# A change to a kernel

A Trainium2 kernel in raw Bass. Each change is traced through the code before it is run; then its result is given, and at the end why.

## The inputs

From the reference program:

~~~python
kernel_name = 'mk_xattn_ffn_d1_seqx_r4_38bf6c'
~~~

The reference program's inputs, by name, type and shape:

~~~text
x: float32 [4, 1024, 256]
ctx_1024: float32 [4, 154, 256]
L0_xattn_Wq: float32 [256, 256]
L0_xattn_Wk: float32 [256, 256]
L0_xattn_Wv: float32 [256, 256]
L0_xattn_Wp: float32 [256, 256]
L0_xattn_bp: float32 [256]
L0_xattn_ln_g: float32 [16]
L0_xattn_ln_b: float32 [16]
L0_ffn_W_gate_router: float32 [256, 8]
L0_ffn_expert_bias: float32 [8]
L0_ffn_Wg: float32 [8, 256, 192]
L0_ffn_Wu: float32 [8, 256, 192]
L0_ffn_Wd: float32 [8, 192, 256]
L0_ffn_Wg_s: float32 [256, 192]
L0_ffn_Wu_s: float32 [256, 192]
L0_ffn_Wd_s: float32 [192, 256]
~~~

## The kernel

This version passes the check below. Parts that the changes do not touch are left out, as marked.

~~~python
from contextlib import ExitStack
import concourse.bass as bass
from concourse import mybir
from concourse.bass import ds
import numpy as np
F32 = mybir.dt.float32
F16 = mybir.dt.float16
I32 = mybir.dt.int32
ALU = mybir.AluOpType
ACT = mybir.ActivationFunctionType
AX = mybir.AxisListType.X
P = 128
B, N, D = 4, 1024, 256
M, H, HD = 154, 16, 16
KC = D // P
GH = 4
G = H // GH
GW = GH * HD
W = -(-GH * M // P)
VC = HD + 1
STEPS = B * G
TT = 2
TILES = B * N // P
E, F = 8, 192
FC = 2
FP = F // FC
SLOTS = 2 * TILES + E
ROW = D + 2
SCALE = 8.0 / HD
EPS = 1e-5
GUARD = 64.0
PV_LAG, O_LAG, Q_LEAD = 1, 6, 4
SEGMENTS = [(-4, 1, "q"), (-2, 1, "q"), (0, 1, "sqp"), (2, 2, "sqp"), (6, 1, "sqpo"), (8, 2, "sqpo"), (12, 2, "spo"), (16, 1, "po"),
            (18, 2, "o")]
G_LAG, H_LAG, D_LAG = 1, 2, 3
SORTED = SLOTS * P
NOWHERE = 1 << 15
BIG = 1e30
CT = 4
def segments(eng, body):
    for first, pairs, kinds in SEGMENTS:
        if pairs == 1:
            for p in range(2):
                body(first + p, p, kinds)
        else:
            with eng.Fori(0, pairs) as i:
                for p in range(2):
                    body(2 * i + (first + p), p, kinds)
def ffn_steps(eng, tiles, body):
    def peeled(j):
        body(j, j % 2, lambda lag: 0 <= j - lag < tiles)
    for j in range(4):
        peeled(j)
    with eng.Fori(2, tiles // 2) as i:
        for p in range(2):
            body(2 * i + p, p, lambda lag: True)
    for j in range(tiles, tiles + 4):
        peeled(j)
def works(kind, s, kinds):
    if kind not in kinds:
        return False
    return not (isinstance(s, int) and kind == "p" and not 0 <= s - PV_LAG < STEPS)
def build(nc, x, xT, ctx2T, wq, wkv, wp, bp, ln_g, ln_b, centre, ident, ident16, mask, maskT, wr, wgu, wd, wgu_s, wd_s, e_bias, tri_c, rev_c, tok_c, tst_c, fill_c,
          x2_rows, x2_cols, sorted_rows, y_rows, out):
    ctx = ExitStack()
    with ctx:
        def sb(name, shape, dt=F32):
            return ctx.enter_context(nc.sbuf_tensor(name, shape, dt))
        def ps(name, shape, dt=F32):
            return ctx.enter_context(nc.psum_tensor(name, shape, dt))
        def sem(name):
            return ctx.enter_context(nc.semaphore(name))
        id32 = sb("id32", [P, P])
# ... lines 74 to 86 left out
        KB = sb("KB", [P, STEPS, W, 2, P], F16)
        VB = sb("VB", [P, STEPS, W, GH * VC])
        x_in = sb("x_in", [P, 2, KC, TT * P])
        X1 = sb("X1", [P, TILES, D])
# ... lines 91 to 93 left out
        sq = sb("sq", [P, TT * D])
# ... lines 95 to 109 left out
        rec = sb("rec", [P, 2, 4 * GH])
        Oat = sb("Oat", [P, 2 * N // P, D])
        c_x = Oat[:, :, :].rearrange("p t r -> p (t r)")[:, 0:KC * B * 2 * M].rearrange("p (k b m) -> p k b m", k=KC, b=B)
        OS = sb("OS", [P, 2, TT, D])
        OT = sb("OT", [P, TT * D])
# ... lines 115 to 118 left out
        LG = sb("LG", [P, TILES, E])
        oln = sb("oln", [P, TT])
        orr = sb("orr", [P, TT])
        def views(memory, *shapes):
            at, out_ = 0, []
            for shape in shapes:
                n_ = int(np.prod(shape))
                v_ = memory[:, at:at + n_]
                if len(shape) == 2:
                    v_ = v_.rearrange("p (a b) -> p a b", a=shape[0])
                if len(shape) == 3:
                    v_ = v_.rearrange("p (a b c) -> p a b c", a=shape[0], b=shape[1])
                out_.append(v_)
                at += n_
            return out_
        probs = Pb[:, :, :, :].rearrange("p a c n -> p (a c n)")
        wgu_sb, wd_sb = views(probs, (KC, E, 2 * F), (FC, E, D))
        ya, = views(probs, (2, 2 * CT, D))
        keys = KB[:, :, :, :, :].rearrange("p a b c d -> p (a b c d)").bitcast(F32)
        XR, wgus_sb = views(keys, (TILES, ROW), (KC, 2 * F))
        vals = VB[:, :, :, :].rearrange("p a b c -> p (a b c)")
        (tri, ones, ebias, rev, tokens, tstart, ex, sc, sbias, cand, oh1, oh2, cum_a, cum_b, slot, small, etf, wts, pos_f, etile, pos,
         wide) = views(vals, (P,), (P,), (E,), (E,), (TILES,), (SLOTS,), *[(TILES, E)] * 9, (16, TILES), (SLOTS,), (2, TILES),
                       (2, TILES), (SLOTS,), (2, TILES), (SLOTS, E))
        etile = etile.bitcast(I32)
        pos = pos.bitcast(I32)
        qmem = qT[:, :, :, :].rearrange("p a g n -> p (a g n)").bitcast(F32)
        wds_sb, x_row, x_col, act_g, h_in, h_col = views(qmem, (FC, D), (2, ROW), (2, D), (2, F), (2, F), (2, D))
        y_out = sq[:, :].rearrange("p (a d) -> p a d", a=2)
        dest_f = rec[:, 0, :]
        dest = rec[:, 1, :].bitcast(I32)
        empty = OS[:, 0, :, :].rearrange("p t d -> p (t d)")[:, 0:ROW]
        bankS = [ps(f"bankS{i}", [P, N]) for i in range(2)]
        bankO = [ps(f"bankO{i}", [P, 512]) for i in range(2)]
        bankQ = ps("bankQ", [P, 512])
        bankR = ps("bankR", [P, 512])
        c_in = sem("c_in")
        x_rows = sem("x_rows")
# ... lines 157 to 212 left out
        kinds_ = ("s", "e")
        f_ld = {k: [sem(f"{k}_ld{i}") for i in range(2)] for k in kinds_}
        f_xt, f_xc, f_gu, f_si, f_h, f_ht, f_hc, f_y, f_yd = (
            {k: sem(f"{k}_{n_}") for k in kinds_} for n_ in ("xt", "xc", "gu", "si", "h", "ht", "hc", "y", "yd"))
        e_dst = sem("e_dst")
        e_chain = sem("e_chain")
        y_st = [sem("y_st0"), sem("y_st1")]
        c_ld = [sem("c_ld0"), sem("c_ld1")]
        c_half = sem("c_half")
        c_sum = sem("c_sum")
        o_st = [sem("o_st0"), sem("o_st1")]
        block = ctx.enter_context(nc.Block())
        N_CONST = 13
        def aside(eng):
            eng.sem_inc(aside_n[eng.engine], 1)
        starts = [(c * P) % M for c in range(W)]
        @block.sync
        def _(sp):
            for dst, src in (
                (cen[:], centre.rearrange("(k p) n -> p k n", p=P)),
                (wq_raw[:], wq.rearrange("(k p) n -> p k n", p=P)),
# ... lines 234 to 241 left out
            ):
                sp.dma_start(dst, src).then_inc(c_in, 16)
            for b in range(B):
                sp.dma_start(X1[:, b * 8:(b + 1) * 8, :],
                             x[b * N:(b + 1) * N, :].rearrange("(t p) d -> p t d", p=P)).then_inc(x_rows, 16)
            def outputs_in(n, p):
                sp.wait_ge(pv_norm, min(2 * n + 8, 2 * STEPS) if isinstance(n, int) else 2 * n + 8)
                aside(sp)
                if not isinstance(n, int) or n >= 2:
                    sp.wait_ge(ot_ready, n - 1)
                aside(sp)
                sp.dma_start(OS[:, p, :, :], Oat[:, ds((2 * n) % 16, TT), :]).then_inc(os_ld[p], 16)
            def store(m, p):
                sp.wait_ge(x2_ready, m + 1)
                aside(sp)
                sp.dma_start(x2_rows.rearrange("(t p) d -> p t d", p=P)[:, ds(2 * m, TT), :], X2[:, p, :, :]).then_inc(x2_st[p], 16)
                sp.wait_ge(x2t_sb, m + 1)
                aside(sp)
                sp.dma_start(x2_cols[ds(m, 1), :, :].rearrange("o p t -> p (o t)"), X2T[:, p, :]).then_inc(x2t_st[p], 16)
            outputs_in(0, 0)
            for m in range(2):
# ... lines 263 to 275 left out
            for dst, src in ((tri, tri_c[0]), (ones, tri_c[1]), (ebias, e_bias.partition_broadcast(P)), (rev, rev_c), (tokens, tok_c),
                             (tstart, tst_c)):
                sp.dma_start(dst, src).then_inc(r_in, 16)
            for dst, src in ((wgus_sb, wgu_s.rearrange("(k p) f -> p k f", p=P)), (wds_sb[0:FP], wd_s.rearrange("(k p) d -> p k d", p=FP))):
                sp.dma_start(dst, src).then_inc(w_in, 16)
            for k in range(KC):
                sp.dma_start(wgu_sb[:, k], wgu[k * P:(k + 1) * P]).then_inc(w_in, 16)
            for k in range(FC):
                sp.dma_start(wd_sb[0:FP, k], wd[k * FP:(k + 1) * FP]).then_inc(w_in, 16)
            for p in range(2):
                sp.wait_ge(x2_st[p], 8 * STEPS)
                sp.wait_ge(x2t_st[p], 8 * STEPS)
            sp.dma_start(XR[:, :, 0:D], x2_rows.rearrange("(t p) d -> p t d", p=P)).then_inc(xr_in, 16)
            def load_shared(j, p, has):
                if has(0):
                    if not isinstance(j, int) or j >= 2:
                        sp.wait_ge(f_gu["s"], j - 1)
                    aside(sp)
                    src = x2_cols[ds(j // 2, 1), :, p * D:(p + 1) * D] if isinstance(j, int) else x2_cols[ds(j // 2, 1), :, p * D:(p + 1) * D]
                    sp.dma_start(x_col[:, p], src.rearrange("o p t -> p (o t)")).then_inc(f_ld["s"][p], 16)
            ffn_steps(sp, TILES, load_shared)
            for i in range(4):
                sp.wait_ge(scat[i], 16 * (2 * TILES // 4))
            def load_rows(j, p, has):
                if has(0):
                    if not isinstance(j, int) or j >= 2:
                        sp.wait_ge(f_xt["e"], j - 1)
                        sp.wait_ge(e_dst, j - 1)
                    aside(sp)
                    sp.dma_start(x_row[:, p], sorted_rows[ds(j, 1), :, :].rearrange("o p r -> p (o r)")).then_inc(f_ld["e"][p], 16)
            ffn_steps(sp, SLOTS, load_rows)
            for i in range(2):
                sp.wait_ge(y_st[i], 8 * SLOTS)
            y_t = y_rows.rearrange("(k t p) d -> p k t d", k=2, p=P)
            for c in range(TILES // CT):
                if c >= 2:
                    sp.wait_ge(c_sum, c - 1)
                for k in range(2):
                    sp.dma_start(ya[:, c % 2, k * CT:(k + 1) * CT], y_t[:, k, c * CT:(c + 1) * CT]) \
                        .then_inc(c_ld[c % 2], 16)
                if c >= 1:
                    sp.wait_ge(c_sum, c)
                    sp.dma_start(out.rearrange("(t p) d -> p t d", p=P)[:, (c - 1) * CT:c * CT], X1[:, (c - 1) * CT:c * CT]) \
                        .then_inc(s_out, 16)
            sp.wait_ge(c_sum, TILES // CT)
            sp.dma_start(out.rearrange("(t p) d -> p t d", p=P)[:, TILES - CT:], X1[:, TILES - CT:]).then_inc(s_out, 16)
            sp.wait_ge(s_out, 16 * (TILES // CT))
        @block.gpsimd
        def _(pool):
            def load(i, p):
                n = 2 * i + p
                if not (isinstance(n, int) and n < 2):
                    pool.wait_ge(u_ready, n - 1)
                pool.dma_start(x_in[:, p, :, :],
                               xT.rearrange("(k p) t -> p k t", p=P)[:, :, ds(256 * n, 256)]).then_inc(x_ld[p], 16)
            load(0, 0)
            load(0, 1)
            pool.dma_start(empty, fill_c).then_inc(fill_in, 16)
            pool.wait_ge(fill_in, 16)
            pool.dma_start(sorted_rows.rearrange("s p r -> p s r"), empty.unsqueeze(1).to_broadcast([P, SLOTS, ROW])).then_inc(filled, 16)
            pool.wait_ge(k_u, 1)
            pool.partition_all_reduce(guard[:, 1:2], guard[:, 0:1], P, bass.bass_isa.ReduceOp.max).then_inc(u_all, 1)
            with pool.Fori(1, STEPS // 2) as i:
                load(i, 0)
                load(i, 1)
            pool.wait_ge(xr_in, 16)
            pool.wait_ge(filled, 16)
            pool.wait_ge(routed, 1)
            for n in range(2 * TILES):
                t, k = divmod(n, 2)
                pool.indirect_dma_start(sorted_rows.rearrange("s p r -> (s p) r"), bass.IndirectOffsetOnAxis(ap=pos[:, k, t:t + 1], axis=0),
                                        XR[:, t, :], None, bounds_check=SORTED - 1, oob_is_err=False).then_inc(scat[n % 4], 16)
            for i in range(SLOTS):
                pool.wait_ge(f_yd["e"], i + 1)
                pool.indirect_dma_start(y_rows, bass.IndirectOffsetOnAxis(ap=dest[:, i % 4:i % 4 + 1], axis=0),
                                        y_out[:, i % 2], None, bounds_check=2 * B * N - 1, oob_is_err=False).then_inc(y_st[i % 2], 16)
        @block.scalar
        def _(act):
            act.preload_act_table_set("natural_log_exp_and_others")
            act.wait_ge(dve_k, 1)
            act.activation(kred[:, 1, :], kred[:, 0, :], ACT.Ln).then_inc(k_ln, 1)
            act.wait_ge(k_ln, 1)
# ... lines 358 to 363 left out
            for w in range(B * W):
# ... lines 365 to 367 left out
                for hl in range(2):
                    src = khl[:, hl, :, :].rearrange("p (s c) d -> p s c d", c=W)[:, b * G:(b + 1) * G, c, :]
                    act.activation(krep[:, w % 2, hl, :, :].rearrange("p g (r d) -> p g r d", d=HD),
                                   src.unsqueeze(2).to_broadcast([P, G, P // HD, HD]), ACT.Copy).then_inc(krep_rd, 1)
            def body(s, p, kinds):
                n, m = s + Q_LEAD, s - O_LAG
                def exp(c):
                    act.wait_ge(s_ready, 5 * s + (c + 1))
                    if not isinstance(s, int) or s >= 2:
                        act.wait_ge(pv_ready, 2 * s - 2)
                    act.wait_ge(ctx_done, 1)
                    act.activation(Pb[:, p, c, :], bankS[(p + c) % 2][:, :], ACT.Exp,
                                   bias=kbias[:, ds(5 * s + c, 1)]).then_inc(exp_done, 1)
                if works("s", s, kinds):
                    exp(0)
                if works("q", s, kinds):
                    act.wait_ge(u_ready, n + 1)
                    act.activation(sq[:, :], bankQ[:, :], ACT.Square).then_inc(sq_ready, 1)
                if works("o", s, kinds):
                    act.wait_ge(ot_ready, m + 1)
                    act.activation(OT[:, :], bankR[:, :], ACT.Copy).then_inc(ot_sb, 1)
                if works("s", s, kinds):
                    exp(1)
                if works("q", s, kinds):
                    act.wait_ge(qv_ready, n + 1)
                    act.activation(qln[:, :], qss[:, :], ACT.Ln).then_inc(act_q, 1)
                    act.wait_ge(act_q, n + 1)
                    act.activation(qr[:, :], qln[:, :], ACT.Exp, scale=-0.5).then_inc(qr_ready, 1)
                if works("s", s, kinds):
                    exp(2)
                if works("o", s, kinds):
                    act.wait_ge(ov_ready, m + 1)
                    act.activation(oln[:, :], omv[:, :, 1], ACT.Ln).then_inc(act_o, 1)
                    act.wait_ge(act_o, m + 1)
                    act.activation(orr[:, :], oln[:, :], ACT.Exp, scale=-0.5).then_inc(or_ready, 1)
                if works("s", s, kinds):
                    exp(3)
                if works("q", s, kinds):
                    act.wait_ge(qt_ready, n + 1)
                    if not (isinstance(n, int) and n < 8):
                        act.wait_ge(s_ready, 5 * (n - 4))
                    aside(act)
                    k = (n // 2) if isinstance(n, int) else (s + Q_LEAD) // 2
                    act.activation(qT[:, ds((n // 4) % 2, 1), :, ds(256 * (n % 4), 256)],
                                   bankQ[:, :].bitcast(F16).rearrange("p (o g t) -> p o g t", o=1, g=G), ACT.Copy).then_inc(q_done, 1)
                if works("s", s, kinds):
                    exp(4)
                if works("o", s, kinds):
                    act.wait_ge(x2t_ready, m + 1)
                    if not isinstance(m, int) or m >= 2:
                        act.wait_ge(lg_ready, m - 1)
                        act.wait_ge(x2t_st[p], 8 * (m - p))
                    act.activation(X2T[:, p, :], bankR[:, :], ACT.Copy).then_inc(x2t_sb, 1)
            segments(act, body)
            act.wait_ge(o_done, STEPS)
            act.wait_ge(r_in, 16 * 6)
            act.activation(ex[:], LG[:], ACT.Exp, scale=-1.0).then_inc(r_exp, 1)
            def ffn(kind, tiles):
                def step(j, p, has):
                    if kind == "e" and has(0):
                        act.wait_ge(f_xt["e"], j + 1)
                        if not isinstance(j, int) or j >= 2:
                            act.wait_ge(f_gu["e"], j - 1)
                        aside(act)
                        act.activation(x_col[:, p], bankO[p][:, 0:D], ACT.Copy).then_inc(f_xc["e"], 1)
                    i = j - G_LAG
                    if has(G_LAG):
                        act.wait_ge(f_gu[kind], i + 1)
                        if not isinstance(j, int) or i >= 2:
                            act.wait_ge(f_h[kind], i - 1)
                        aside(act)
                        act.activation(act_g[:, 1 - p], bankS[1 - p][:, 0:F], ACT.Silu).then_inc(f_si[kind], 1)
                ffn_steps(act, tiles, step)
            ffn("s", TILES)
            ffn("e", SLOTS)
        @block.tensor
        def _(pe):
            pe.wait_ge(c_in, 16 * N_CONST)
            for mt in range(KC):
# ... lines 447 to 460 left out
            for w in range(B * W):
# ... lines 462 to 468 left out
                last.then_inc(kt_rd, 1)
            def body(s, p, kinds):
                n, m = s + Q_LEAD, s - O_LAG
                def scores(c):
                    if not works("s", s, kinds):
                        return
                    if c == 0:
                        pe.wait_ge(q_done, s + 4 if "q" in kinds else STEPS)
                        pe.wait_ge(ctx_done, 1)
                    if not isinstance(s, int) or 5 * s + c >= 2:
# ... lines 479 to 551 left out
                if works("o", s, kinds):
# ... lines 553 to 557 left out
                    last.then_inc(lg_ready, 1)
            segments(pe, body)
            pe.wait_ge(r_in, 16 * 6)
            pe.wait_ge(r_tot, 1)
            pe.matmul(bankQ[:, 0:E], tri, small[:, 0, 0:E], start=True, stop=True)
            pe.matmul(bankQ[:, E:2 * E], ones, small[:, 0, 0:E], start=True, stop=True).then_inc(r_sum, 1)
            def ffn(kind, tiles):
                def expert(i):
                    return pe.value_load(etile[0:1, ds(i, 1)], min_val=0, max_val=E - 1)
                def step(j, p, has):
                    q = 1 - p
                    if kind == "e" and has(0):
                        pe.wait_ge(f_ld["e"][p], 8 * (j - p) + 16)
                        if not isinstance(j, int) or j >= 2:
                            pe.wait_ge(f_xc["e"], j - 1)
                        for k in range(KC):
                            last = pe.transpose(bankO[p][:, k * P:(k + 1) * P], x_row[:, p, k * P:(k + 1) * P], id32[:, :])
                        last.then_inc(f_xt["e"], 1)
                    i = j - G_LAG
                    if has(G_LAG):
                        if kind == "e":
                            e_ = expert(i)
                            pe.wait_ge(f_xc["e"], i + 1)
                        else:
                            pe.wait_ge(f_ld["s"][q], 8 * (i - q) + 16)
                        if not isinstance(j, int) or i >= 2:
                            pe.wait_ge(f_h[kind], i - 1)
                        for k in range(KC):
                            rhs = wgu_sb[:, k, ds(e_, 1), :].rearrange("p o f -> p (o f)") if kind == "e" else wgus_sb[:, k, :]
                            last = pe.matmul(bankS[q][:, 0:2 * F], x_col[:, q, k * P:(k + 1) * P], rhs, start=(k == 0), stop=(k == KC - 1))
                        last.then_inc(f_gu[kind], 1)
                    i = j - D_LAG
                    if has(D_LAG):
                        if kind == "e":
                            e_ = expert(i)
                        pe.wait_ge(f_hc[kind], i + 1)
                        if not isinstance(j, int) or i >= 2:
                            pe.wait_ge(f_yd[kind], i - 1)
                        for k in range(FC):
                            rhs = wd_sb[0:FP, k, ds(e_, 1), :].rearrange("p o d -> p (o d)") if kind == "e" else wds_sb[0:FP, k, :]
                            last = pe.matmul(bankS[q][:, 512:512 + D], h_col[0:FP, q, k * P:(k + 1) * P], rhs, start=(k == 0), stop=(k == FC - 1))
                        last.then_inc(f_y[kind], 1)
                    i = j - H_LAG
                    if has(H_LAG):
                        pe.wait_ge(f_h[kind], i + 1)
                        if not isinstance(j, int) or i >= 2:
                            pe.wait_ge(f_hc[kind], i - 1)
                        for k in range(FC):
                            last = pe.transpose((bankQ, bankR)[p][0:FP, k * P:(k + 1) * P], h_in[:, p, k * FP:(k + 1) * FP], id32[:, :])
                        last.then_inc(f_ht[kind], 1)
                ffn_steps(pe, tiles, step)
            pe.wait_ge(w_in, 16 * (2 + KC + FC))
            ffn("s", TILES)
            pe.wait_ge(routed, 1)
            ffn("e", SLOTS)
        @block.vector
        def _(dve):
            link_n = [0]
            def link(ins):
                link_n[0] += 1
                ins.then_inc(pre, 1)
                dve.wait_ge(pre, link_n[0])
# ... lines 620 to 642 left out
            for w in range(B * W):
# ... lines 644 to 647 left out
                if w >= 2:
                    dve.wait_ge(dve_k if False else kv_used, w - 1)
                dve.tensor_tensor(kgrp[:, w % 2, :, :, :].rearrange("p g d j -> p g j d"),
                                  src[:, 0:D].rearrange("p (g j d) -> p g j d", g=G, j=GH), m_, ALU.mult).then_inc(pre, 1)
                link_n[0] += 1
                dve.tensor_tensor(VB[:, b * G:(b + 1) * G, c, :].rearrange("p g (j d) -> p g j d", d=VC)[:, :, :, 0:HD],
# ... lines 654 to 661 left out
            R = STEPS * W
# ... lines 663 to 679 left out
            link(dve.tensor_reduce(kred[:, 3, :], ktmp[:], AX, ALU.add))
            dve.tensor_scalar(kred[:, 3, :], kred[:, 3, :], 1e-30, None, ALU.add).then_inc(dve_k, 1)
            dve.wait_ge(k_ln, 4)
            link(dve.scalar_tensor_tensor(out=kred[:, 0, :], in0=kred[:, 5, :], scalar=float(HD) ** 0.5, in1=kbias[:],
# ... lines 684 to 686 left out
            link(dve.tensor_scalar(guard[:, 3:4], guard[:, 1:2], -GUARD, 0.0, ALU.add, ALU.max))
            dve.tensor_scalar(kbias[:], kbias[:], guard[:, 3:4], None, ALU.subtract).then_inc(dve_k, 1)
            for w in range(B * W):
                b, c = divmod(w, W)
# ... lines 691 to 697 left out
            def body(s, p, kinds):
                n, m = s + Q_LEAD, s - O_LAG
                QL, OL = 5, 4
                def q(k, ins):
                    ins.then_inc(dve_q, 1)
                    dve.wait_ge(dve_q, QL * n + k)
                def o(k, ins):
                    ins.then_inc(dve_o, 1)
                    dve.wait_ge(dve_o, OL * m + k)
                def norm(bank):
# ... lines 708 to 714 left out
                    r = rec[:, bank, :].rearrange("p (t j) -> p t j", t=4)
                    dve.reciprocal(r, src[:, :, :, HD]).then_inc(dve_p, 1)
                    dve.wait_ge(dve_p, 2 * v + (bank + 1))
                    aside(dve)
                    dst = Oat[:, ds(8 * ((v // 4) % 2) + 4 * bank, 4), ds(GW * (v % 4), GW)].rearrange("p t (j d) -> p t j d", d=HD)
                    dve.tensor_tensor(dst, src[:, :, :, 0:HD], r.unsqueeze(3).to_broadcast([P, 4, GH, HD]), ALU.mult).then_inc(pv_norm, 1)
                if works("q", s, kinds):
                    aside(dve)
# ... lines 723 to 737 left out
                if works("o", s, kinds):
# ... lines 739 to 753 left out
                    o(4, last)
                    dve.tensor_scalar(omv[:, :, 1], omv[:, :, 1], EPS, None, ALU.add).then_inc(ov_ready, 1)
                if works("q", s, kinds):
                    dve.wait_ge(qr_ready, n + 1)
# ... lines 758 to 778 left out
                if works("o", s, kinds):
                    dve.wait_ge(lg_ready, m + 1)
                    dve.tensor_copy(LG[:, ds(2 * m, TT), :], bankR[:, 0:TT * E].rearrange("p (t e) -> p t e", e=E)).then_inc(o_done, 1)
            segments(dve, body)
            dve.wait_ge(r_exp, 1)
# ... lines 784 to 802 left out
            while step_ < TILES:
# ... lines 804 to 806 left out
                step_ *= 2
            dve.tensor_copy(small[:, 0, 0:E], a_[:, TILES - 1, :]).then_inc(r_tot, 1)
            link(dve.tensor_tensor(slot, a_, oh1, ALU.subtract))
            link(dve.tensor_tensor(slot, slot, oh2, ALU.subtract))
# ... lines 811 to 834 left out
            link(dve.tensor_copy(pos, pos_f))
            link(dve.tensor_tensor(wide, tstart.unsqueeze(2).to_broadcast([P, SLOTS, E]), ends.unsqueeze(1).to_broadcast([P, SLOTS, E]), ALU.is_ge))
            link(dve.tensor_reduce(etf, wide, AX, ALU.add))
            link(dve.tensor_scalar(etf, etf, float(E - 1), None, ALU.min))
            link(dve.tensor_copy(etile, etf))
            link(dve.tensor_copy(XR[:, :, D], tokens))
            dve.tensor_scalar(XR[:, :, D + 1], small[:, 2], -1.0, float(E), ALU.mult, ALU.add).then_inc(routed, 1)
            def ffn(kind, tiles):
                def step(j, p, has):
                    q = 1 - p
                    if kind == "e" and has(0):
                        dve.wait_ge(f_ld["e"][p], 8 * (j - p) + 16)
                        if not isinstance(j, int) or j >= 4:
                            dve.wait_ge(y_st[p], 8 * (j - p) - 16)
                        aside(dve)
                        dve.tensor_scalar(dest_f[:, p:p + 1], x_row[:, p, D + 1:D + 2], etf[:, ds(j, 1)], float(B * N),
                                          ALU.not_equal, ALU.mult).then_inc(e_chain, 1)
                        dve.wait_ge(e_chain, j + 1)
                        aside(dve)
                        dve.tensor_tensor(dest[:, ds(j % 4, 1)], dest_f[:, p:p + 1], x_row[:, p, D:D + 1], ALU.add).then_inc(e_dst, 1)
                    i = j - D_LAG
                    if has(D_LAG):
                        dve.wait_ge(f_y[kind], i + 1)
                        if kind == "s":
                            xt = X1[:, ds(i, 1), :].rearrange("p o d -> p (o d)")
                            dve.tensor_tensor(xt, xt, bankS[q][:, 512:512 + D], ALU.add).then_inc(f_yd["s"], 1)
                        else:
                            if not isinstance(j, int) or i >= 2:
                                dve.wait_ge(y_st[q], 8 * (i - q))
                            aside(dve)
                            dve.tensor_copy(y_out[:, q], bankS[q][:, 512:512 + D]).then_inc(f_yd["e"], 1)
                    i = j - G_LAG
                    if has(G_LAG):
                        dve.wait_ge(f_si[kind], i + 1)
                        if not isinstance(j, int) or i >= 2:
                            dve.wait_ge(f_ht[kind], i - 1)
                        dve.tensor_tensor(h_in[:, q], act_g[:, q], bankS[q][:, F:2 * F], ALU.mult).then_inc(f_h[kind], 1)
                    i = j - H_LAG
                    if has(H_LAG):
                        dve.wait_ge(f_ht[kind], i + 1)
                        if not isinstance(j, int) or i >= 2:
                            dve.wait_ge(f_y[kind], i - 1)
                        aside(dve)
                        dve.tensor_copy(h_col[0:FP, p], (bankQ, bankR)[p][0:FP, 0:D]).then_inc(f_hc[kind], 1)
                ffn_steps(dve, tiles, step)
            ffn("s", TILES)
            ffn("e", SLOTS)
            for c in range(TILES // CT):
                dve.wait_ge(c_ld[c % 2], 32 * (c // 2 + 1))
                for k in range(2):
                    for t in range(CT):
                        tile = c * CT + t
                        last = dve.scalar_tensor_tensor(out=X1[:, tile, :], in0=ya[:, c % 2, k * CT + t], scalar=wts[:, k, tile:tile + 1],
                                                        in1=X1[:, tile, :], op0=ALU.mult, op1=ALU.add)
# ... lines 889 to 892 left out
_OUT = (B, N, D)
def kernel(**inputs):
# ... lines 895 to 924 left out
    a["rev_c"] = np.tile(np.arange(E, 0, -1, dtype=np.float32), (P, 1))
    a["tok_c"] = (np.arange(TILES)[None, :] * P + row[:, None]).astype(np.float32)
    a["tst_c"] = np.tile(np.arange(SLOTS, dtype=np.float32) * P, (P, 1))
# ... lines 928 to 930 left out
    args = {n: nc.dram_tensor(f"in_{n}", v.shape, mybir.dt.from_np(v.dtype), kind="ExternalInput").ap() for n, v in a.items()}
    out = nc.dram_tensor("out", (B * N, D), F32, kind="ExternalOutput").ap()
    scratch = {n: nc.dram_tensor(n, shape, F32, kind="Internal").ap() for n, shape in (
# ... lines 934 to 938 left out
~~~

## The check

Each version is built for the chip and then run in the instruction-level simulator with its race detector on. The run must end, and the outputs must be finite and agree with the reference within bounds. A version can fail by a data race, a semaphore race, a deadlock, NaN or inf, wrong values, a read of memory that it has not written, or a refusal by the build. The simulator fills memory that was never written with NaN and refuses most reads of bytes that still belong to an earlier tile. The race detector takes semaphore waits and drains, with what follows from them, as order. Queue order serves between TensorE's matmuls and transposes, except in the row-tile case below; on another engine it does not order a compute instruction's write after an earlier compute instruction's read, whatever the distance. It also counts as data races, when nothing orders them, two engines on one PSUM bank and 32-partition quadrant, reads included; two matmuls from different row tiles of one tiling mode into one bank and quadrant; and two Pool instructions in which different Q7 cores both read or both write the same 16 partitions, the cores being counted from each operand's start partition. A wait on an engine's compute instruction covers its earlier compute instructions. Most reads of SBUF or PSUM bytes last written under another tensor's name are refused, padding included.

## Change 1, to the kernel above

~~~diff
--- before.py
+++ after.py
@@ -32,7 +32,6 @@
 PV_LAG, O_LAG, Q_LEAD = 1, 6, 4
 SEGMENTS = [(-4, 1, "q"), (-2, 1, "q"), (0, 1, "sqp"), (2, 2, "sqp"), (6, 1, "sqpo"), (8, 2, "sqpo"), (12, 2, "spo"), (16, 1, "po"),
             (18, 2, "o")]
-G_LAG, H_LAG, D_LAG = 1, 2, 3
 SORTED = SLOTS * P
 NOWHERE = 1 << 15
 BIG = 1e30
@@ -46,16 +45,13 @@
             with eng.Fori(0, pairs) as i:
                 for p in range(2):
                     body(2 * i + (first + p), p, kinds)
-def ffn_steps(eng, tiles, body):
-    def peeled(j):
-        body(j, j % 2, lambda lag: 0 <= j - lag < tiles)
-    for j in range(4):
-        peeled(j)
-    with eng.Fori(2, tiles // 2) as i:
-        for p in range(2):
-            body(2 * i + p, p, lambda lag: True)
-    for j in range(tiles, tiles + 4):
-        peeled(j)
+def quads(eng, tiles, body):
+    body(0)
+    with eng.Fori(1, tiles // 4 - 1) as a:
+        body(a)
+    body(tiles // 4 - 1)
+def more(a, tiles):
+    return not (isinstance(a, int) and a == tiles // 4 - 1)
 def works(kind, s, kinds):
     if kind not in kinds:
         return False
@@ -143,10 +139,9 @@
         etile = etile.bitcast(I32)
         pos = pos.bitcast(I32)
         qmem = qT[:, :, :, :].rearrange("p a g n -> p (a g n)").bitcast(F32)
-        wds_sb, x_row, x_col, act_g, h_in, h_col = views(qmem, (FC, D), (2, ROW), (2, D), (2, F), (2, F), (2, D))
-        y_out = sq[:, :].rearrange("p (a d) -> p a d", a=2)
-        dest_f = rec[:, 0, :]
-        dest = rec[:, 1, :].bitcast(I32)
+        wds_sb, x_col, act_g, h_in, h_col = views(qmem, (FC, D), (4, D), (4, F), (2, F), (4, D))
+        x_row, y_out, dest_f, dest = views(Oat[:, :, :].rearrange("p t r -> p (t r)"), (4, ROW), (4, D), (2, 2), (SLOTS,))
+        dest = dest.bitcast(I32)
         empty = OS[:, 0, :, :].rearrange("p t d -> p (t d)")[:, 0:ROW]
         bankS = [ps(f"bankS{i}", [P, N]) for i in range(2)]
         bankO = [ps(f"bankO{i}", [P, 512]) for i in range(2)]
@@ -216,11 +211,13 @@
             {k: sem(f"{k}_{n_}") for k in kinds_} for n_ in ("xt", "xc", "gu", "si", "h", "ht", "hc", "y", "yd"))
         e_dst = sem("e_dst")
         e_chain = sem("e_chain")
-        y_st = [sem("y_st0"), sem("y_st1")]
+        y_st = [sem(f"y_st{i}") for i in range(4)]
         c_ld = [sem("c_ld0"), sem("c_ld1")]
         c_half = sem("c_half")
         c_sum = sem("c_sum")
         o_st = [sem("o_st0"), sem("o_st1")]
+        def gate_bank(k):
+            return bankS[k // 2][:, (k % 2) * 512:(k % 2) * 512 + 512]
         block = ctx.enter_context(nc.Block())
         N_CONST = 13
         def aside(eng):
@@ -286,26 +283,27 @@
                 sp.wait_ge(x2_st[p], 8 * STEPS)
                 sp.wait_ge(x2t_st[p], 8 * STEPS)
             sp.dma_start(XR[:, :, 0:D], x2_rows.rearrange("(t p) d -> p t d", p=P)).then_inc(xr_in, 16)
-            def load_shared(j, p, has):
-                if has(0):
-                    if not isinstance(j, int) or j >= 2:
-                        sp.wait_ge(f_gu["s"], j - 1)
+            def load_shared(a):
+                for h in range(2):
+                    if not isinstance(a, int) or a >= 1:
+                        sp.wait_ge(f_gu["s"], 4 * a + (2 * h - 2))
                     aside(sp)
-                    src = x2_cols[ds(j // 2, 1), :, p * D:(p + 1) * D] if isinstance(j, int) else x2_cols[ds(j // 2, 1), :, p * D:(p + 1) * D]
-                    sp.dma_start(x_col[:, p], src.rearrange("o p t -> p (o t)")).then_inc(f_ld["s"][p], 16)
-            ffn_steps(sp, TILES, load_shared)
+                    sp.dma_start(x_col[:, 2 * h:2 * h + 2], x2_cols[ds(2 * a + h, 1), :, :].rearrange("o p (t c) -> p (o t) c", t=2)) \
+                        .then_inc(f_ld["s"][h], 16)
+            quads(sp, TILES, load_shared)
             for i in range(4):
                 sp.wait_ge(scat[i], 16 * (2 * TILES // 4))
-            def load_rows(j, p, has):
-                if has(0):
-                    if not isinstance(j, int) or j >= 2:
-                        sp.wait_ge(f_xt["e"], j - 1)
-                        sp.wait_ge(e_dst, j - 1)
+            def load_rows(a):
+                for h in range(2):
+                    if not isinstance(a, int) or a >= 1:
+                        sp.wait_ge(f_xt["e"], 2 * a + (h - 1))
+                        sp.wait_ge(e_dst, 2 * a + (h - 1))
                     aside(sp)
-                    sp.dma_start(x_row[:, p], sorted_rows[ds(j, 1), :, :].rearrange("o p r -> p (o r)")).then_inc(f_ld["e"][p], 16)
-            ffn_steps(sp, SLOTS, load_rows)
-            for i in range(2):
-                sp.wait_ge(y_st[i], 8 * SLOTS)
+                    sp.dma_start(x_row[:, 2 * h:2 * h + 2], sorted_rows[ds(4 * a + 2 * h, 2), :, :].rearrange("t p r -> p t r")) \
+                        .then_inc(f_ld["e"][h], 16)
+            quads(sp, SLOTS, load_rows)
+            for i in range(4):
+                sp.wait_ge(y_st[i], 4 * SLOTS)
             y_t = y_rows.rearrange("(k t p) d -> p k t d", k=2, p=P)
             for c in range(TILES // CT):
                 if c >= 2:
@@ -347,8 +345,8 @@
                                         XR[:, t, :], None, bounds_check=SORTED - 1, oob_is_err=False).then_inc(scat[n % 4], 16)
             for i in range(SLOTS):
                 pool.wait_ge(f_yd["e"], i + 1)
-                pool.indirect_dma_start(y_rows, bass.IndirectOffsetOnAxis(ap=dest[:, i % 4:i % 4 + 1], axis=0),
-                                        y_out[:, i % 2], None, bounds_check=2 * B * N - 1, oob_is_err=False).then_inc(y_st[i % 2], 16)
+                pool.indirect_dma_start(y_rows, bass.IndirectOffsetOnAxis(ap=dest[:, i:i + 1], axis=0),
+                                        y_out[:, i % 4], None, bounds_check=2 * B * N - 1, oob_is_err=False).then_inc(y_st[i % 4], 16)
         @block.scalar
         def _(act):
             act.preload_act_table_set("natural_log_exp_and_others")
@@ -422,22 +420,23 @@
             act.wait_ge(o_done, STEPS)
             act.wait_ge(r_in, 16 * 6)
             act.activation(ex[:], LG[:], ACT.Exp, scale=-1.0).then_inc(r_exp, 1)
+            def columns(a):
+                for h in range(2):
+                    act.wait_ge(f_xt["e"], 2 * a + (h + 1))
+                    act.activation(x_col[:, 2 * h:2 * h + 2], bankO[h][:, :].rearrange("p (t c) -> p t c", t=2), ACT.Copy) \
+                        .then_inc(f_xc["e"], 1)
             def ffn(kind, tiles):
-                def step(j, p, has):
-                    if kind == "e" and has(0):
-                        act.wait_ge(f_xt["e"], j + 1)
-                        if not isinstance(j, int) or j >= 2:
-                            act.wait_ge(f_gu["e"], j - 1)
-                        aside(act)
-                        act.activation(x_col[:, p], bankO[p][:, 0:D], ACT.Copy).then_inc(f_xc["e"], 1)
-                    i = j - G_LAG
-                    if has(G_LAG):
-                        act.wait_ge(f_gu[kind], i + 1)
-                        if not isinstance(j, int) or i >= 2:
-                            act.wait_ge(f_h[kind], i - 1)
-                        aside(act)
-                        act.activation(act_g[:, 1 - p], bankS[1 - p][:, 0:F], ACT.Silu).then_inc(f_si[kind], 1)
-                ffn_steps(act, tiles, step)
+                def gates(a):
+                    for k in range(4):
+                        act.wait_ge(f_gu[kind], 4 * a + (k + 1))
+                        if not isinstance(a, int) or a >= 1:
+                            act.wait_ge(f_h[kind], 4 * a + (k - 3))
+                        act.activation(act_g[:, k], gate_bank(k)[:, 0:F], ACT.Silu).then_inc(f_si[kind], 1)
+                    if kind == "e" and more(a, tiles):
+                        columns(a + 1)
+                if kind == "e":
+                    columns(0)
+                quads(act, tiles, gates)
             ffn("s", TILES)
             ffn("e", SLOTS)
         @block.tensor
@@ -561,51 +560,62 @@
             pe.wait_ge(r_tot, 1)
             pe.matmul(bankQ[:, 0:E], tri, small[:, 0, 0:E], start=True, stop=True)
             pe.matmul(bankQ[:, E:2 * E], ones, small[:, 0, 0:E], start=True, stop=True).then_inc(r_sum, 1)
+            def expert(tile):
+                return pe.value_load(etile[0:1, ds(tile, 1)], min_val=0, max_val=E - 1)
+            def transposes(a, h):
+                pe.wait_ge(f_ld["e"][h], 16 * a + 16)
+                for t in range(2):
+                    for k in range(KC):
+                        last = pe.transpose(bankO[h][:, (t * KC + k) * P:(t * KC + k + 1) * P], x_row[:, 2 * h + t, k * P:(k + 1) * P], id32[:, :])
+                last.then_inc(f_xt["e"], 1)
             def ffn(kind, tiles):
-                def expert(i):
-                    return pe.value_load(etile[0:1, ds(i, 1)], min_val=0, max_val=E - 1)
-                def step(j, p, has):
-                    q = 1 - p
-                    if kind == "e" and has(0):
-                        pe.wait_ge(f_ld["e"][p], 8 * (j - p) + 16)
-                        if not isinstance(j, int) or j >= 2:
-                            pe.wait_ge(f_xc["e"], j - 1)
-                        for k in range(KC):
-                            last = pe.transpose(bankO[p][:, k * P:(k + 1) * P], x_row[:, p, k * P:(k + 1) * P], id32[:, :])
-                        last.then_inc(f_xt["e"], 1)
-                    i = j - G_LAG
-                    if has(G_LAG):
-                        if kind == "e":
-                            e_ = expert(i)
-                            pe.wait_ge(f_xc["e"], i + 1)
-                        else:
-                            pe.wait_ge(f_ld["s"][q], 8 * (i - q) + 16)
-                        if not isinstance(j, int) or i >= 2:
-                            pe.wait_ge(f_h[kind], i - 1)
-                        for k in range(KC):
-                            rhs = wgu_sb[:, k, ds(e_, 1), :].rearrange("p o f -> p (o f)") if kind == "e" else wgus_sb[:, k, :]
-                            last = pe.matmul(bankS[q][:, 0:2 * F], x_col[:, q, k * P:(k + 1) * P], rhs, start=(k == 0), stop=(k == KC - 1))
+                def four(a):
+                    def up(k, e_):
+                        if k % 2 == 0:
+                            if kind == "e":
+                                pe.wait_ge(f_xc["e"], 2 * a + (k // 2 + 1))
+                            else:
+                                pe.wait_ge(f_ld["s"][k // 2], 16 * a + 16)
+                        for c in range(KC):
+                            rhs = wgu_sb[:, c, ds(e_, 1), :].rearrange("p o f -> p (o f)") if kind == "e" else wgus_sb[:, c, :]
+                            last = pe.matmul(gate_bank(k)[:, 0:2 * F], x_col[:, k, c * P:(c + 1) * P], rhs, start=(c == 0), stop=(c == KC - 1))
                         last.then_inc(f_gu[kind], 1)
-                    i = j - D_LAG
-                    if has(D_LAG):
-                        if kind == "e":
-                            e_ = expert(i)
-                        pe.wait_ge(f_hc[kind], i + 1)
-                        if not isinstance(j, int) or i >= 2:
-                            pe.wait_ge(f_yd[kind], i - 1)
-                        for k in range(FC):
-                            rhs = wd_sb[0:FP, k, ds(e_, 1), :].rearrange("p o d -> p (o d)") if kind == "e" else wds_sb[0:FP, k, :]
-                            last = pe.matmul(bankS[q][:, 512:512 + D], h_col[0:FP, q, k * P:(k + 1) * P], rhs, start=(k == 0), stop=(k == FC - 1))
+                    def turn(k):
+                        pe.wait_ge(f_h[kind], 4 * a + (k + 1))
+                        for c in range(FC):
+                            last = pe.transpose((bankQ, bankR)[k % 2][0:FP, c * P:(c + 1) * P], h_in[:, k % 2, c * FP:(c + 1) * FP], id32[:, :])
+                        last.then_inc(f_ht[kind], 1)
+                    def down(k, e_):
+                        pe.wait_ge(f_hc[kind], 4 * a + (k + 1))
+                        if k >= 2 or not isinstance(a, int) or a >= 1:
+                            pe.wait_ge(f_yd[kind], 4 * a + (k - 1))
+                        for c in range(FC):
+                            rhs = wd_sb[0:FP, c, ds(e_, 1), :].rearrange("p o d -> p (o d)") if kind == "e" else wds_sb[0:FP, c, :]
+                            last = pe.matmul((bankQ, bankR)[k % 2][:, D:2 * D], h_col[0:FP, k, c * P:(c + 1) * P], rhs,
+                                             start=(c == 0), stop=(c == FC - 1))
                         last.then_inc(f_y[kind], 1)
-                    i = j - H_LAG
-                    if has(H_LAG):
-                        pe.wait_ge(f_h[kind], i + 1)
-                        if not isinstance(j, int) or i >= 2:
-                            pe.wait_ge(f_hc[kind], i - 1)
-                        for k in range(FC):
-                            last = pe.transpose((bankQ, bankR)[p][0:FP, k * P:(k + 1) * P], h_in[:, p, k * FP:(k + 1) * FP], id32[:, :])
-                        last.then_inc(f_ht[kind], 1)
-                ffn_steps(pe, tiles, step)
+                    e_ = [None] * 4
+                    if kind == "e":
+                        e_[0] = expert(4 * a)
+                    for k in range(4):
+                        up(k, e_[k])
+                        if kind == "e" and k < 3:
+                            e_[k + 1] = expert(4 * a + (k + 1))
+                        if k >= 1:
+                            turn(k - 1)
+                        if k >= 2:
+                            down(k - 2, e_[k - 2])
+                    if kind == "e" and more(a, tiles):
+                        transposes(a + 1, 0)
+                    turn(3)
+                    down(2, e_[2])
+                    if kind == "e" and more(a, tiles):
+                        transposes(a + 1, 1)
+                    down(3, e_[3])
+                if kind == "e":
+                    transposes(0, 0)
+                    transposes(0, 1)
+                quads(pe, tiles, four)
             pe.wait_ge(w_in, 16 * (2 + KC + FC))
             ffn("s", TILES)
             pe.wait_ge(routed, 1)
@@ -839,44 +849,54 @@
             link(dve.tensor_copy(etile, etf))
             link(dve.tensor_copy(XR[:, :, D], tokens))
             dve.tensor_scalar(XR[:, :, D + 1], small[:, 2], -1.0, float(E), ALU.mult, ALU.add).then_inc(routed, 1)
+            def places(a):
+                for h in range(2):
+                    dve.wait_ge(f_ld["e"][h], 16 * a + 16)
+                    aside(dve)
+                    dve.tensor_tensor(dest_f[:, h], x_row[:, 2 * h:2 * h + 2, D + 1], etf[:, ds(4 * a + 2 * h, 2)], ALU.not_equal).then_inc(e_chain, 1)
+                    dve.wait_ge(e_chain, 2 * a + (h + 1))
+                    aside(dve)
+                    dve.scalar_tensor_tensor(out=dest[:, ds(4 * a + 2 * h, 2)], in0=dest_f[:, h], scalar=float(B * N),
+                                             in1=x_row[:, 2 * h:2 * h + 2, D], op0=ALU.mult, op1=ALU.add).then_inc(e_dst, 1)
             def ffn(kind, tiles):
-                def step(j, p, has):
-                    q = 1 - p
-                    if kind == "e" and has(0):
-                        dve.wait_ge(f_ld["e"][p], 8 * (j - p) + 16)
-                        if not isinstance(j, int) or j >= 4:
-                            dve.wait_ge(y_st[p], 8 * (j - p) - 16)
+                def four(a):
+                    def inner(k):
+                        dve.wait_ge(f_si[kind], 4 * a + (k + 1))
+                        if k >= 2 or not isinstance(a, int) or a >= 1:
+                            dve.wait_ge(f_ht[kind], 4 * a + (k - 1))
+                        dve.tensor_tensor(h_in[:, k % 2], act_g[:, k], gate_bank(k)[:, F:2 * F], ALU.mult).then_inc(f_h[kind], 1)
+                    def columns(k):
+                        dve.wait_ge(f_ht[kind], 4 * a + (k + 1))
                         aside(dve)
-                        dve.tensor_scalar(dest_f[:, p:p + 1], x_row[:, p, D + 1:D + 2], etf[:, ds(j, 1)], float(B * N),
-                                          ALU.not_equal, ALU.mult).then_inc(e_chain, 1)
-                        dve.wait_ge(e_chain, j + 1)
-                        aside(dve)
-                        dve.tensor_tensor(dest[:, ds(j % 4, 1)], dest_f[:, p:p + 1], x_row[:, p, D:D + 1], ALU.add).then_inc(e_dst, 1)
-                    i = j - D_LAG
-                    if has(D_LAG):
-                        dve.wait_ge(f_y[kind], i + 1)
+                        dve.tensor_copy(h_col[0:FP, k], (bankQ, bankR)[k % 2][0:FP, 0:D]).then_inc(f_hc[kind], 1)
+                    def result(k):
+                        dve.wait_ge(f_y[kind], 4 * a + (k + 1))
                         if kind == "s":
-                            xt = X1[:, ds(i, 1), :].rearrange("p o d -> p (o d)")
-                            dve.tensor_tensor(xt, xt, bankS[q][:, 512:512 + D], ALU.add).then_inc(f_yd["s"], 1)
+                            aside(dve)
+                            xt = X1[:, ds(4 * a + k, 1), :].rearrange("p o d -> p (o d)")
+                            dve.tensor_tensor(xt, xt, (bankQ, bankR)[k % 2][:, D:2 * D], ALU.add).then_inc(f_yd["s"], 1)
                         else:
-                            if not isinstance(j, int) or i >= 2:
-                                dve.wait_ge(y_st[q], 8 * (i - q))
+                            if not isinstance(a, int) or a >= 1:
+                                dve.wait_ge(y_st[k], 16 * a)
                             aside(dve)
-                            dve.tensor_copy(y_out[:, q], bankS[q][:, 512:512 + D]).then_inc(f_yd["e"], 1)
-                    i = j - G_LAG
-                    if has(G_LAG):
-                        dve.wait_ge(f_si[kind], i + 1)
-                        if not isinstance(j, int) or i >= 2:
-                            dve.wait_ge(f_ht[kind], i - 1)
-                        dve.tensor_tensor(h_in[:, q], act_g[:, q], bankS[q][:, F:2 * F], ALU.mult).then_inc(f_h[kind], 1)
-                    i = j - H_LAG
-                    if has(H_LAG):
-                        dve.wait_ge(f_ht[kind], i + 1)
-                        if not isinstance(j, int) or i >= 2:
-                            dve.wait_ge(f_y[kind], i - 1)
-                        aside(dve)
-                        dve.tensor_copy(h_col[0:FP, p], (bankQ, bankR)[p][0:FP, 0:D]).then_inc(f_hc[kind], 1)
-                ffn_steps(dve, tiles, step)
+                            dve.tensor_copy(y_out[:, k], (bankQ, bankR)[k % 2][:, D:2 * D]).then_inc(f_yd["e"], 1)
+                    inner(0)
+                    inner(1)
+                    columns(0)
+                    inner(2)
+                    columns(1)
+                    result(0)
+                    inner(3)
+                    columns(2)
+                    result(1)
+                    columns(3)
+                    result(2)
+                    if kind == "e" and more(a, tiles):
+                        places(a + 1)
+                    result(3)
+                if kind == "e":
+                    places(0)
+                quads(dve, tiles, four)
             ffn("s", TILES)
             ffn("e", SLOTS)
             for c in range(TILES // CT):
~~~

### Trace

1. Hunks in order.
 - `G_LAG, H_LAG, D_LAG` go; `ffn_steps` becomes `quads` (first quad, a loop, last quad) plus `more`.
 - `qmem` is re-cut: `x_col` 4, `act_g` 4, `h_in` 2, `h_col` 4. `x_row`, `y_out`, `dest_f`, `dest` move into `Oat`.
 - `y_st` has four semaphores; `gate_bank(k)` names the four 512-column halves of `bankS`.
 - SP: loads come in pairs of tiles, and the `f_gu`, `f_xt`, `e_dst` thresholds are recounted.
 - Pool: `dest[:, i:i+1]`, `y_out[:, i % 4]`, `y_st[i % 4]`.
 - ACT: `columns(a)` drains `bankO[h]` whole; `gates(a)` does four Silu.
 - PE: `transposes`, `up`, `turn`, `down`. The down output moves from `bankS[q][:, 512:]` to `(bankQ, bankR)[k % 2][:, D:2 * D]`. The wait on `f_hc` before each h transpose goes.
 - DVE: `places`, `inner`, `columns`, `result`, in a fixed order per quad.

2. Space in views. `qmem`: 512 + 1024 + 768 + 384 + 1024 = 3712 floats. The printed ACT write indexes `qT` as 2 halves, G = 4 and 1024 columns, with a 16-bit source: 8192 halves, or 4096 floats. It fits. `Oat` has 16 * 256 = 4096 floats; 1032 + 1024 + 4 + 72 = 2132 fits.

3. Are the old bytes of `Oat` still being read when `x_row` is loaded? The OS load leads to the layer norm, to `x2_ready`, and to the store, whose `x2_st` SP awaits at `8 * STEPS` before the FFN. The lines between are partly left out, but the printed end waits close the chain. The tensor name stays `Oat`, and `x_row` is written by DMA before PE and DVE read it.

4. Trip counts. TILES = 32 gives 8 quads, SLOTS = 72 gives 18. `y_st[i]` ends at 18 * 16 = 288 = `4 * SLOTS`. `f_ld["e"][h]` rises 16 per quad, and the wait is `16 * a + 16`. The load for a + 1 first waits for `f_xt` and `e_dst` at 2a + h + 1, so both readers of the previous count have passed. No semaphore ambiguity is seen.

5. Gate banks: `up` has no wait on `f_h`. Does `up(0)` of quad a + 1 overwrite columns still read? `turn(3)` of quad a, earlier on PE, waits for `f_h >= 4a+4`, so `inner(3)` is done, and it followed `f_si`. ACT and DVE have both finished with the four banks. Closed.

6. `bankO`: `transposes(a+1, h)` writes it after the `up` calls waited for `f_xc >= 2a+1` and `2a+2`. Closed. `x_col` for a + 1 is written by ACT after `f_gu >= 4a+4`; closed. `act_g[k]` waits for `f_h` at 4a + k - 3, the inner that read it a quad before; closed.

7. `bankQ` and `bankR` now carry both the transposed h and the down result. PE order in a quad: up0, up1, turn0, up2, turn1, down0, up3, turn2, down1, turn3, down2, down3. DVE order: inner0, inner1, columns0, inner2, columns1, result0, inner3, columns2, result1, columns3, result2, result3.
 The even steps use `bankQ`, a tensor of 512 fp32 columns, one bank.
 - turn0 writes columns 0:256; columns0 reads them after `f_ht >= 1`.
 - down0 waits for `f_hc >= 1`, so columns0 has ended. It writes 256:512 of the same bank and sets `f_y = 1`.
 - result0 waits for `f_y >= 1` and reads `bankQ[:, D:2 * D]`.
 - turn2 is the next PE writer of `bankQ`. Does it wait for result0?

8. The only wait in `turn(2)` is `pe.wait_ge(f_h[kind], 4 * a + (k + 1))`, at a = 0 `f_h >= 3`. The third increment is that of inner2. On DVE inner2 stands before columns1 and result0, so the wait is already met before result0 begins.
 Between down0 and turn2, PE runs only up3, and in the shared phase `up(3)` takes no wait as k is odd. The wait on `f_yd` stands in `down(2)`, `f_yd >= 1`, after turn2. So PE may write `bankQ[0:96, 0:256]` while result0 reads `bankQ[:, 256:512]` on all partitions. Quadrants 0 to 2 are shared.

9. Could another chain order them? turn2 precedes result0 only if DVE waits for `f_ht >= 3`, or for something that follows it, first. DVE's waits on PE counts before result0 are `f_ht >= 1` (inner2), `f_ht >= 2` (columns1) and `f_y >= 1`, and its `f_si >= 3` (inner2) carries PE only through up2. In the other direction PE would need `f_yd >= 1` or `f_h >= 4` (inner3 follows result0), and neither stands before turn2. No order either way.
 The Trainium skill's PSUM page says that two engines on one bank and quadrant collide even on disjoint columns, so the disjoint ranges do not help.

10. The same on `bankR`: turn3 waits for `f_h >= 4`, inner3, which stands before result1; result1 reads `bankR[:, D:2 * D]` and `f_yd >= 2` is asked only in `down(3)`. Also unordered. Across quads turn0 waits for `f_h >= 4a+5`, an inner after result3, so that edge is ordered.

11. Deadlock: turn0 needs inner0; down0 needs columns0; inner2 needs up2 and turn0; result0 needs down0; inner3 needs up3 and turn1; columns2 needs turn2; result1 needs down1; down2 needs columns2 and result0; down3 needs columns3 and result1. `places(a+1)` needs loads that await transposes and places of quad a. `result(k)` awaits `y_st[k] >= 16a`, served by Pool from the previous quad. No cycle.

12. Rest. `dest_f` is rewritten after a load that itself waited for `e_dst`, so its old read is done. `h_col[k]` is rewritten after a later `f_ht`, which covers the older down matmul. `dest` has one column per slot, never reused. The operands of `places` are ordinary SBUF ones of shape [128, 2]. Nothing fails at build on the printed lines.

13. Forecast: the unordered pair of step 8 appears in the very first shared quad and in every later one, with no semaphore path in either direction. The detector should report a PSUM bank conflict between the PE transpose and the DVE add. No earlier fault is found.

Verdict before the run: it fails with a data race (chance of passing: 4 in 100).

### Result

The version failed with a data race.

~~~text
PsumBankConflict: PSUM bank conflict (core 0): DVE READ(bankQ) and the earlier PE WRITE(bankQ) both use PSUM bank 6, partitions 0-31, and nothing orders them: the earlier instruction is PE instruction #1630 and engine DVE is only synchronized with PE instructions through #1626.
Prior Instruction I-4079 :  PE Matmult out=[dt.float32@bankQ_set+128:[[512, 96], [1, 128]]] in=[dt.float32@id32_set:[[128, 128], [1, 128]], dt.float32@qT_set+2400:[[4096, 128], [1, 96]]] start_tensor_calc=True stop_tensor_calc=True is_transpose=True tile_size=(128, 128) tile_position=(0, 0)  update:S[s_ht]++1
Current Instruction I-6341 : DVE TensorTensor out=[dt.float32@X1_set:[[8192, 128], [1, 256]]] in=[dt.float32@X1_set:[[8192, 128], [1, 256]], dt.float32@bankQ_set+256:[[512, 128], [1, 256]]] op=AluOpType.add  update:S[s_yd]++1
~~~

## Trying a fix

Steps 8 and 9 already found this fault. The PE transpose of `turn(2)`, instruction #1630, writes `bankQ`, and the DVE add of `result(0)` reads `bankQ+256`. DVE is synchronized with PE only through #1626. Step 10's `bankR` pair, `turn(3)` and `result(1)`, needs the same `f_yd` wait before the transpose.

~~~diff
--- before.py
+++ after.py
@@ -583,4 +583,6 @@
                     def turn(k):
                         pe.wait_ge(f_h[kind], 4 * a + (k + 1))
+                        if k >= 2:
+                            pe.wait_ge(f_yd[kind], 4 * a + (k - 1))
                         for c in range(FC):
                             last = pe.transpose((bankQ, bankR)[k % 2][0:FP, c * P:(c + 1) * P], h_in[:, k % 2, c * FP:(c + 1) * FP], id32[:, :])
~~~

`turn(2)` now waits for `f_yd` at 4a+1, the end of `result(0)`, and `turn(3)` for 4a+2, the end of `result(1)`. For `turn(0)` and `turn(1)` the wait on `f_h` already covers the previous quad. The new risk is a deadlock, but `result(0)` needs only `down(0)` and `turn(1)`, and `result(1)` only `down(1)`, `turn(2)` and `up(3)`, all earlier on PE. A second fault in the expert phase, hidden so far, remains possible. Chance of passing: 85 in 100.

The patched version passed the check.

The pass confirms that the two `f_yd` waits close both pairs; it was not run on a chip. The patch cures the fault and gives up the overlap of `turn(2)` and `turn(3)` with the results two tiles back. The `f_yd` wait in `down(2)` and `down(3)` now repeats one already met. The forecast's "`result(0)` needs only `down(0)` and `turn(1)`" is false for later expert quads: it also waits for `y_st[0]`, and `result(1)` for `y_st[1]`. Pool's stores of the previous quad raise both, and those need no transpose of the current quad, so no cycle arises.

## Why change 1 failed

The rule is the Trainium skill's, on its PSUM page: a TensorE write and a VectorE read on one bank and quadrant collide even at disjoint columns. A chip would be harmed when the two overlap in time. Before change 1 the down product sat in `bankS[q][:, 512:512 + D]`, another bank than the transposed h, so no transpose had to wait for the reader of that product.

The trace in hindsight. Step 8 decided it and holds, as does step 9, which ruled out both directions. Step 10's second pair, turn3 against result1 on `bankR`, was not reached by the failing run; the patched version orders it with the same line. Step 3 leaned in part on left-out lines; the patched version keeps the same `Oat` views, and the check accepts them.

To carry over. When a change moves a matmul result into free columns of a bank that another PE step also writes, check that the next PE write to that bank in a quadrant the reader also touches is ordered after the reader of the moved result, or the reader after that write; disjoint columns do not separate engines.
